# A change to a kernel

A Trainium2 kernel in raw Bass. Each change is traced through the code before it is run; then its result is given, and at the end why.

## The inputs

From the reference program:

~~~python
kernel_name = 'mk_rec_standalone_d1_rec_r8_69cc1f'
_drawn_inputs = setup_inputs
def setup_inputs(seed: int=0):
    np.random.seed(seed)
    _w = jnp.asarray
    def _rec_inputs():
        import jax
        import jax.numpy as jnp
        _rk = jax.random.key(seed)
        r_bottom_output = -0.000185639 + 0.999941 * jax.random.normal(jax.random.fold_in(_rk, 1), (2048, 27, 128), jnp.float32)
        r_bottom_mlp_output = -1.39393e-06 + 0.999914 * jax.random.normal(jax.random.fold_in(_rk, 2), (2048, 128), jnp.float32)
        return (r_bottom_output, r_bottom_mlp_output)
    r_bottom_output, r_bottom_mlp_output = _rec_inputs()
    def _L0_rec_setup():
        import jax, jax.numpy as jnp
        import numpy as np
        B, F, D = (4096, 27, 128)
        NUM_PAIRS = F * (F - 1) // 2
        NUM_INTER = D + NUM_PAIRS + 1
        MLP_SIZES = [1024, 1024, 512, 256]
        OUT_DIM = 1
        _TRIL_I, _TRIL_J = np.tril_indices(F, -1)
        def _interact(bottom_output, bottom_mlp_output):
            dots = jnp.einsum('bfd,bgd->bfg', bottom_output, bottom_output)
            pairs = dots[:, _TRIL_I, _TRIL_J]
            pad = jnp.zeros((bottom_mlp_output.shape[0], 1), bottom_mlp_output.dtype)
            return jnp.concatenate([bottom_mlp_output, pairs, pad], axis=1)
        key = jax.random.key(seed)
        ks = jax.random.split(key, 16)
        inp = {'bottom_output': jax.random.normal(ks[0], (B, F, D), jnp.float32), 'bottom_mlp_output': jax.random.normal(ks[1], (B, D), jnp.float32)}
        dims = [NUM_INTER] + MLP_SIZES
        k = 2
        for li in range(len(MLP_SIZES)):
            fan_in, fan_out = (dims[li], dims[li + 1])
            w = jax.random.normal(ks[k], (fan_out, fan_in), jnp.float32) / np.sqrt(fan_in)
            if li == 0:
                w = w.at[:, -1].set(0.0)
            inp[f'w{li}'] = w
            inp[f'b{li}'] = jnp.zeros((fan_out,), jnp.float32)
            k += 1
        inp['w_out'] = jax.random.normal(ks[k], (OUT_DIM, MLP_SIZES[-1]), jnp.float32) / np.sqrt(MLP_SIZES[-1])
        inp['b_out'] = jnp.zeros((OUT_DIM,), jnp.float32)
        return inp
    _L0_rec_all = _L0_rec_setup()
    _L0_rec_in = {k: v for k, v in _L0_rec_all.items() if k in ('w0', 'b0', 'w1', 'b1', 'w2', 'b2', 'w3', 'b3', 'w_out', 'b_out')}
    del _L0_rec_all
    return {'r_bottom_output': r_bottom_output, 'r_bottom_mlp_output': r_bottom_mlp_output, 'L0_rec_w0': _L0_rec_in['w0'], 'L0_rec_b0': _L0_rec_in['b0'], 'L0_rec_w1': _L0_rec_in['w1'], 'L0_rec_b1': _L0_rec_in['b1'], 'L0_rec_w2': _L0_rec_in['w2'], 'L0_rec_b2': _L0_rec_in['b2'], 'L0_rec_w3': _L0_rec_in['w3'], 'L0_rec_b3': _L0_rec_in['b3'], 'L0_rec_w_out': _L0_rec_in['w_out'], 'L0_rec_b_out': _L0_rec_in['b_out']}
def setup_inputs(seed=0):
    import zlib
    import numpy as np
    out = dict(_drawn_inputs(seed))
    spreads = {'L0_rec_b0': (0.0, 0.8),
     'L0_rec_b1': (0.0, 0.8),
     'L0_rec_b2': (0.0, 0.761),
     'L0_rec_b3': (0.0, 0.678)}
    factors = {}
    for name, (base, spread) in spreads.items():
        noise = np.random.default_rng([zlib.crc32(name.encode()), seed]).standard_normal(out[name].shape)
        drawn = base * np.exp(spread * noise) if base else spread * noise
        out[name] = jnp.asarray(drawn.astype(out[name].dtype))
    for name, factor in factors.items():
        out[name] = (out[name] * factor).astype(out[name].dtype)
    return out
~~~

## The kernel

This version passes the check below. Parts that the changes do not touch are left out, as marked.

~~~python
from contextlib import ExitStack
import concourse.bass as bass
from concourse import mybir
F32 = mybir.dt.float32
F32R = mybir.dt.float32r
ALU = mybir.AluOpType
ACT = mybir.ActivationFunctionType
BATCH, FEATS, DIM = 2048, 27, 128
PAIRS = FEATS * (FEATS - 1) // 2
LAYERS = [(DIM + PAIRS + 1, 1024), (1024, 1024), (1024, 512), (512, 256)]
P = 128
CHUNK = 256
CHUNKS = BATCH // CHUNK
GROUP = 4
RUN = CHUNK // GROUP
GROUP_ROWS = GROUP * FEATS
QUAD = 32
UNIT_GROUPS = 4
UNIT_COLS = UNIT_GROUPS * GROUP_ROWS
UNITS = RUN // UNIT_GROUPS
ROWS_RING = 8
K_TILES = [-(-k // P) for k, _ in LAYERS]
M_TILES = [m // P for _, m in LAYERS]
TILE0 = [sum(K_TILES[j] * M_TILES[j] for j in range(n)) for n in range(5)]
W0_GROUPS = TILE0[1] // 4
W_GROUPS = TILE0[4] // 4 + 1
W0_ALL, SMALL, W1_ALL = list(range(W0_GROUPS)), [W0_GROUPS], list(range(9, 25))
W2_ALL, W3_ALL = list(range(25, 33)), list(range(33, 35))
ORDER = W0_ALL + SMALL + W1_ALL + W2_ALL + W3_ALL
BEFORE_CHUNK = ORDER.index(W1_ALL[0])
HIGH, LOW, ALL = (0, 1), (2,), (0, 1, 2)
FIRST_SLOT = [sum(M_TILES[:n]) for n in range(4)]
SLOTS = sum(M_TILES)
LAST_LAYER = [(0, 0, 3, HIGH), (1, 0, 3, HIGH), (0, 3, 4, HIGH), (1, 3, 4, HIGH), (0, 0, 4, LOW), (1, 0, 4, LOW)]
ACC_RING, GRAM_RING, TURN_RING, UNIT_BANKS = 3, 4, 4, 2
XT_RING, UNIT_LAG = 4, 1
assert ACC_RING + 1 + GRAM_RING == 8
RING_OF = [n % 3 for n in range(SLOTS - 1)] + [1]
HOOK, FIRST_HOOK, UNITS_A_HOOK = 36, 6, 2
W1_HOOK, FIRST_UNIT = 2, 6
AHEAD, AHEAD_HOOK = 2, 48
AHEAD_UNITS = AHEAD * UNITS_A_HOOK
FULL_ROWS = 112
EARLY_SLOTS = 8
OUT_HOOK, EARLY_TILES = 1, 4
def groups_for(layer, m):
    first = ORDER.index([W0_ALL, W1_ALL, W2_ALL, W3_ALL][layer][0])
    return first + (m + 1) * K_TILES[layer] // 4
def slot_before(slot, first):
    def bank(of):
        return ACC_RING if first and of == ACC_RING else RING_OF[of % SLOTS]
    for of in range(slot - 1, -1 if first else slot - 1 - SLOTS, -1):
        if bank(of) == bank(slot):
            return of
    return None
def slot_of(layer, m):
    return FIRST_SLOT[layer] + m
PIECES = [(0, 9, 14, 0), (9, 4, 14, P), (13, 5, 13, P + 56), (18, 8, 13, 2 * P)]
PIECES_OF = [sum(q // P == t for _, _, _, q in PIECES) for t in range(3)]
BAND = [(q + i * nk, nk) for f, nf, nk, q in PIECES for i in range(nf)]
PAD_ROW, TILE_ROWS = 2 * P + 8 * 13, [9 * 14, 4 * 14 + 5 * 13, 8 * 13 + 1]
# ... lines 62 to 65 left out
        place = []
# ... lines 67 to 77 left out
ROW_RUNS = band_of_rows()
assert len({q + i * d for _, n, q, d in ROW_RUNS for i in range(n)}) == PAIRS
def unit_steps(n, ahead):
    steps = []
    for i in range(UNITS_A_HOOK):
        if n < UNITS // UNITS_A_HOOK:
            steps.append(("raw", ahead, n * UNITS_A_HOOK + i))
    for i in range(UNITS_A_HOOK):
        if n >= UNIT_LAG:
            steps.append(("gram", ahead, (n - UNIT_LAG) * UNITS_A_HOOK + i))
    return steps
UNIT_HOOKS = UNITS // UNITS_A_HOOK + UNIT_LAG
def first_steps():
    steps = []
    for u in range(0, UNITS + 2, 2):
        if u < UNITS:
            steps += [("turn", u), ("turn", u + 1)]
        if u:
            steps += [("early", u - 2), ("early", u - 1)]
    return steps + [("spill",), ("gather",), ("mlp",)] + [("weights", n) for n in range(BEFORE_CHUNK)]
def first_hooks():
    places = [FIRST_UNIT + 5 * i for i in range(UNIT_HOOKS)]
    hooks = [[] for _ in range(3 * sum(K_TILES[n] * M_TILES[n] for n in range(3)) // FIRST_HOOK)]
    for n in range(BEFORE_CHUNK, W_GROUPS):
        hooks[W1_HOOK + 2 * (n - BEFORE_CHUNK)].append(("weights", n))
    for u, place in enumerate(places):
        hooks[place] += unit_steps(u, 1)
    assert places[-1] < AHEAD_HOOK
    for n in range(AHEAD):
        hooks[AHEAD_HOOK + 6 * n] += unit_steps(n, 2)
    return hooks
def hooks_of(now, ahead):
    hooks = [unit_steps(n, 1) for n in range(AHEAD, UNIT_HOOKS)] if now else []
    if ahead:
        hooks += [[] for _ in range(len(hooks), 3 * TILE0[2] // HOOK)] + [unit_steps(n, 2) for n in range(AHEAD)]
    return hooks
def chunk_steps(now, ahead, first):
    steps, done = [], 0
    hooks = first_hooks() if first else hooks_of(now, ahead)
# ... lines 117 to 130 left out
                steps.append(("out",))
    if first:
        steps += [("mm", 0, m, 0, 1, ALL) for m in range(EARLY_TILES)]
        steps += [("pairs", 0)]
    for layer in range(3):
        for m in range(M_TILES[layer]):
            if (layer, m) == (2, 2) and now:
# ... lines 138 to 146 left out
def steps_of(c):
    fixed = isinstance(c, int)
    return chunk_steps(not (fixed and c == CHUNKS - 1), not (fixed and c >= CHUNKS - 2), fixed and c == 0)
def dlrm_program(nc, x, x_mlp, w0, b0, w1, b1, w2, b2, w3, b3, w_out, b_out, y):
    weights = [w0, w1, w2, w3]
    biases = [b0, b1, b2, b3]
    with ExitStack() as ctx:
        def sb(name, shape, dt=F32):
            return ctx.enter_context(nc.sbuf_tensor(name, shape, dt))
        def sem(name):
            return ctx.enter_context(nc.semaphore(name))
        def shared(*specs):
            with ExitStack() as inner:
                return [inner.enter_context(nc.sbuf_tensor(n, s, F32)) for n, s in specs]
        w_hi = sb("w_hi", [P, TILE0[4] * P], F32R)
        w_raw, = shared(("w_raw", [P, TILE0[4] * P]))
        w_lo = sb("w_lo", [P, TILE0[4] * P], F32R)
        x0 = sb("x0", [P, 4, 2, CHUNK], F32R)
        pairs = sb("pairs", [P, 3, CHUNK])
# ... lines 166 to 169 left out
        early_rows, = shared(("early_rows", [P, EARLY_SLOTS, UNIT_GROUPS, DIM]))
        h_b = sb("h_b", [P, 8, 2, CHUNK], F32R)
        rows = sb("rows", [P, ROWS_RING, UNIT_GROUPS, DIM])
        mlp_rows = sb("mlp_rows", [P, 2, P])
        xt = sb("xt", [P, XT_RING, UNIT_GROUPS, GROUP * QUAD])
        grams = sb("grams", [P, FEATS, RUN])
# ... lines 176 to 181 left out
        acc = ctx.enter_context(nc.psum_tensor("acc", [P, ACC_RING, 512], F32))
        side_ps = ctx.enter_context(nc.psum_tensor("side_ps", [P, 512], F32))
        gram_ps = ctx.enter_context(nc.psum_tensor("gram_ps", [P, GRAM_RING, 512], F32))
# ... lines 185 to 187 left out
        w1_loaded = [sem(f"w1_loaded{i}") for i in range(4)]
        w2_loaded = [sem(f"w2_loaded{i}") for i in range(2)]
        w3_loaded = sem("w3_loaded")
        early_loaded = [sem(f"early_loaded{i}") for i in range(UNITS)]
        rows_loaded = [sem(f"rows_loaded{i}") for i in range(ROWS_RING)]
        mlp_loaded = sem("mlp_loaded")
        ident_ready = sem("ident_ready")
        pairs_zeroed = sem("pairs_zeroed")
        xt_zeroed = sem("xt_zeroed")
        w_turned = sem("w_turned")
        w_hi_done = sem("w_hi_done")
        w_done = sem("w_done")
        turned = sem("turned")
        xt_done = sem("xt_done")
        gram_done = sem("gram_done")
        grams_done = sem("grams_done")
        spilled = sem("spilled")
        gathered = [sem(f"gathered{t}") for t in range(3)]
        pairs_hi_done = sem("pairs_hi_done")
        pairs_done = sem("pairs_done")
        filled = sem("filled")
# ... lines 209 to 228 left out
        blocks = nc.dram_tensor("blocks", (QUAD, FEATS, CHUNK), F32).ap()
        def split_count(c, slot):
            return c * FIRST_SLOT[3] + slot + 1
        def slot_count(c, slot):
            return c * SLOTS + slot + 1
        def acc_slot(c, slot):
            if isinstance(c, int) and c == 0 and slot == ACC_RING:
                return side_ps[:, 0:CHUNK]
            return acc[:, RING_OF[slot], 0:CHUNK]
        def turned_bank(u):
            return side_ps if u % TURN_RING == ACC_RING else acc[:, u % TURN_RING]
        mlp_bank = side_ps[:, 0:CHUNK]
        out_bank = side_ps[0:1, CHUNK:]
        def in_tile(layer, k, part):
            src = x0 if layer == 0 else h_b if layer == 2 else h_a
            return src[:, k, part, :]
        def weight(part, layer, m, k):
            t = TILE0[layer] + m * K_TILES[layer] + k
            return part[:, t * P:(t + 1) * P]
        def weight_bank(n):
            return gram_ps[:, n % GRAM_RING if n < BEFORE_CHUNK else UNIT_BANKS + n % 2, :]
        def raw_rows(n):
            k = 512 if n == 0 else LAYERS[n][0]
            return w_raw[:, TILE0[n] * P:TILE0[n + 1] * P].rearrange("p (m k) -> p m k", k=k)
        def samples(d, u, j, s):
            if isinstance(d, int) and d == 0:
                at = GROUP_ROWS * j + FEATS * s
                return xt[:, u % XT_RING].rearrange("p j n -> p (j n)")[:, at:at + QUAD]
            return xt[:, u % XT_RING, j, QUAD * s:QUAD * (s + 1)]
        def early_xt(u):
            return xt[:, u % XT_RING].rearrange("p j n -> p (j n)")[:, 0:UNIT_COLS].rearrange("p (q h) -> p q h", h=UNIT_GROUPS)
        def gram_found(d, u):
            bank = u % GRAM_RING if isinstance(d, int) and d == 0 else u % UNIT_BANKS
            return gram_ps[:, bank, 0:P].rearrange("p (j f) -> p j f", f=QUAD)[:, :, 0:FEATS]
        def gram_place(u):
            return grams[:, :, u * UNIT_GROUPS:(u + 1) * UNIT_GROUPS].rearrange("p g j -> p j g")
        def turned_cols(u):
            return turned_bank(u)[:, 0:UNIT_COLS].rearrange("p (h q) -> p q h", h=UNIT_GROUPS)
        def spill_quad(engine, s):
            engine.dma_start(blocks[:, :, s * RUN:(s + 1) * RUN], grams[QUAD * s:QUAD * (s + 1)]).then_inc(spilled, 16)
        def gather_piece(engine, f, nf, nk, q):
            src = bass.AP(blocks.tensor, ((FEATS + 1) * f + 1) * CHUNK, [[(FEATS + 1) * CHUNK, nf], [CHUNK, nk], [1, CHUNK]])
            engine.dma_start(pairs[q % P:q % P + nf * nk, q // P], src).then_inc(gathered[q // P], 16)
        def early_rows_of(u):
            if u < EARLY_SLOTS:
                return early_rows[:, u]
            u -= EARLY_SLOTS
            return rows[:, u]
        def tile_of_group(g):
            return 4 * (g if g < W0_GROUPS else g - 1)
        def cols(ap):
            return ap.rearrange("p (s i) -> p s i", s=GROUP)
        def by_sample(ap):
            return ap.rearrange("p (i s) -> p s i", s=GROUP)
        block = ctx.enter_context(nc.Block())
        @block.sync
        def _(sp):
            def load_early(u):
                sp.dma_start(early_rows_of(u)[0:FULL_ROWS], x_full[0, u]).then_inc(early_loaded[u], 16)
            def load_rows(d, u):
                if isinstance(d, int) and d == 1 and u < ROWS_RING:
                    sp.wait_ge(turned, EARLY_SLOTS + u + 1)
                else:
                    sp.wait_ge(xt_done, d * UNITS + u + 1 - ROWS_RING)
                r = u % ROWS_RING
                for q in range(DIM // QUAD):
                    dst = rows[QUAD * q:QUAD * (q + 1), r].rearrange("p j (a i) -> p (j a) i", i=QUAD)
                    if isinstance(d, int) and d == CHUNKS - 1:
                        n = FEATS if u == UNITS - 1 else QUAD
                        src = bass.AP(x.tensor, d * step_c + u * step_u + QUAD * q, [[DIM, n]] + block_dims)
                        sp.dma_start(dst[0:n], src).then_inc(rows_loaded[r], 16)
                    else:
                        sp.dma_start(dst, x_blocks[q][d, u]).then_inc(rows_loaded[r], 16)
            def load_weights(layer, w, m0, m1, loaded):
                sp.dma_start(raw_rows(layer)[:, m0:m1, :],
                             w.rearrange("(m p) k -> p m k", p=P)[:, m0:m1, :]).then_inc(loaded, 16)
            def spill(d, quads=range(GROUP)):
                sp.wait_ge(grams_done, d * UNITS + UNITS)
                for s in quads:
                    spill_quad(sp, s)
            def gather(d, pieces=PIECES):
                sp.wait_ge(spilled, (d + 1) * GROUP * 16)
                if isinstance(d, int) and d == 0:
                    sp.wait_ge(pairs_zeroed, 1)
                for piece in pieces:
                    gather_piece(sp, *piece)
            def load_mlp(d):
                sp.dma_start(mlp_rows[:, :, :], mlp_view[d]).then_inc(mlp_loaded, 16)
            def store_y(c):
                sp.wait_ge(out_drained, c + 1)
                sp.dma_start(y_view[c], y_row[:, :]).then_inc(y_stored, 16)
            def chunk(c):
                sp.wait_ge(mlp_turned, c + 1)
                load_mlp(c + 1)
                start = isinstance(c, int) and c == 0
                for u in range(ROWS_RING if start else ROWS_RING + AHEAD_UNITS, UNITS):
                    load_rows(c + 1, u)
                    if u == UNITS - 4 and not start:
                        store_y(c - 1)
                more = not (isinstance(c, int) and c == CHUNKS - 2)
                if more:
                    for u in range(ROWS_RING):
                        load_rows(c + 2, u)
                spill(c + 1)
                gather(c + 1)
                if more:
                    for u in range(ROWS_RING, ROWS_RING + AHEAD_UNITS):
                        load_rows(c + 2, u)
            w0_rows = w0.rearrange("(m p) k -> p m k", p=P)
            for u in range(UNITS):
                load_early(u)
            sp.dma_start(stage_w0[:, :, :], w0_rows).then_inc(w0_loaded, 16)
            load_mlp(0)
            r = 0
            for b, m in zip(biases + [w_out], M_TILES + [2]):
                src = b.rearrange("o (m p) -> (o m) p", p=P) if b is w_out else b.rearrange("(m p) -> m p", p=P)
                sp.dma_start(stage_small[r:r + m, :], src).then_inc(small_loaded, 16)
                r += m
            sp.dma_start(bout[:, :], b_out.rearrange("(o n) -> o n", o=1)).then_inc(small_loaded, 16)
            spill(0, (0, 1))
            gather(0, PIECES[0::2])
            for t in range(3):
                sp.wait_ge(gathered[t], 16 * PIECES_OF[t])
            load_weights(1, w1, 0, 2, w1_loaded[0])
            for u in range(ROWS_RING // 2):
                load_rows(1, u)
            for i in range(1, 4):
                load_weights(1, w1, 2 * i, 2 * i + 2, w1_loaded[i])
            for u in range(ROWS_RING // 2, ROWS_RING):
                load_rows(1, u)
            for i in range(2):
                load_weights(2, w2, 2 * i, 2 * i + 2, w2_loaded[i])
            load_weights(3, w3, 0, 2, w3_loaded)
            chunk(0)
            with sp.Fori(1, CHUNKS - 2) as c:
                chunk(c)
            chunk(CHUNKS - 2)
            store_y(CHUNKS - 2)
            store_y(CHUNKS - 1)
            sp.wait_ge(y_stored, 16 * CHUNKS)
        @block.gpsimd
        def _(pool):
            nc.gpsimd.memset(ident[:], 0.0).then_inc(ident_ready, 1)
            pool.wait_ge(ident_ready, 1)
            nc.gpsimd.affine_select(out=ident[:], in_=ident[:], compare_op=ALU.not_equal, fill=1.0, base=0,
                                    pattern=[[-1, P]], channel_multiplier=1).then_inc(ident_ready, 1)
            nc.gpsimd.memset(pairs[:], 0.0).then_inc(pairs_zeroed, 1)
            for t, n in enumerate(TILE_ROWS):
                nc.gpsimd.memset(raw_rows(0)[:, :, DIM + t * P + n:DIM + (t + 1) * P], 0.0)
            pool.wait_ge(w0_loaded, 16)
            ordered = raw_rows(0)[:, :, DIM:]
            for col, n, q, step in ROW_RUNS[0::2]:
                nc.gpsimd.tensor_copy(ordered[:, :, q:q + (n - 1) * step + 1:step], stage_w0[:, :, DIM + col:DIM + col + n])
            nc.gpsimd.tensor_copy(ordered[:, :, PAD_ROW:PAD_ROW + 1], stage_w0[:, :, DIM + PAIRS:]).then_inc(w0_in_order, 1)
            def split_low(c, layer, m):
                slot, h = slot_of(layer, m), h_b if layer == 1 else h_a
                pool.wait_ge(high_done, split_count(c, slot))
                nc.gpsimd.tensor_tensor(h[:, m, 1, :], h_full[:, slot % 2, :], h[:, m, 0, :].bitcast(F32),
                                        ALU.subtract).then_inc(split_done, 1)
            def chunk(c):
                for step in steps_of(c):
                    if step[0] == "mm":
                        _, layer, m, _, k1, parts = step
                        if k1 == K_TILES[layer] and 2 in parts and layer < 3:
                            split_low(c, layer, m)
            chunk(0)
            with pool.Fori(1, CHUNKS - 2) as c:
                chunk(c)
            chunk(CHUNKS - 2)
            chunk(CHUNKS - 1)
        @block.tensor
        def _(pe):
            def turn_weights(n):
                g, bank, ring = ORDER[n], weight_bank(n), GRAM_RING
                if n < ring:
                    pe.wait_ge(grams_done, UNITS + 1 - ring + n)
                elif n < BEFORE_CHUNK:
                    pe.wait_ge(w_done, n + 1 - ring)
                else:
                    pe.wait_ge(w_done, n - 1)
                if g == W0_GROUPS:
                    pe.wait_ge(small_loaded, 6 * 16)
                    last = nc.tensor.transpose(bank[:, 0:24], stage_small[0:24, :], ident[0:24, 0:24])
                    last.then_inc(w_turned, 1)
                    return
                if g < W0_GROUPS:
                    layer, m, part = 0, g, 0
                    if g == 0:
                        pe.wait_ge(w0_in_order, 2)
                        pe.wait_ge(w0_loaded, 16)
                else:
                    row, part = (g - W0_GROUPS - 1) // 2, (g - W0_GROUPS - 1) % 2
                    if row < 8:
                        layer, m, loaded = 1, row, w1_loaded[row // 2]
                    elif row < 12:
                        layer, m, loaded = 2, row - 8, w2_loaded[(row - 8) // 2]
                    else:
                        layer, m, part, loaded = 3, g - W3_ALL[0], 0, w3_loaded
                    if part == 0:
                        pe.wait_ge(loaded, 16)
                src = raw_rows(layer)[:, m, :]
                for k in range(4):
                    at = (4 * part + k) * P
                    cols_k = stage_w0[:, m, 0:DIM] if layer == 0 and k == 0 else src[:, at:at + P]
                    last = nc.tensor.transpose(bank[:, k * P:(k + 1) * P], cols_k, ident[:])
                last.then_inc(w_turned, 1)
            def turn_rows(u, src):
                for j in range(UNIT_GROUPS):
                    last = nc.tensor.transpose(turned_bank(u)[:, j * GROUP_ROWS:(j + 1) * GROUP_ROWS],
                                               src[0:GROUP_ROWS, j, :], ident[0:GROUP_ROWS, 0:GROUP_ROWS])
                last.then_inc(turned, 1)
            def turn_early(u):
                pe.wait_ge(early_loaded[u], 16)
                if u >= TURN_RING:
                    pe.wait_ge(xt_done, u + 1 - TURN_RING)
                turn_rows(u, early_rows_of(u))
            def gram(d, u):
                pe.wait_ge(xt_done, d * UNITS + u + 1)
                if isinstance(d, int) and d == 0 and u == 0:
                    pe.wait_ge(xt_zeroed, 1)
                if isinstance(d, int) and d == 0:
                    if u >= GRAM_RING:
                        pe.wait_ge(grams_done, u + 1 - GRAM_RING)
                elif isinstance(d, int) and d == 1 and u < UNIT_BANKS:
                    if u == 0:
                        pe.wait_ge(w_done, BEFORE_CHUNK)
                else:
                    pe.wait_ge(grams_done, d * UNITS + u + 1 - UNIT_BANKS)
                for j in range(UNIT_GROUPS):
                    for s in range(GROUP):
                        at, one = slice(QUAD * s, QUAD * (s + 1)), samples(d, u, j, s)
                        last = nc.tensor.matmul(gram_found(d, u)[at, j], one, one[:, 0:FEATS],
                                                start=True, stop=True, tile_position=(0, QUAD * s))
                last.then_inc(gram_done, 1)
            def turn_mlp(d):
                pe.wait_ge(mlp_loaded, (d + 1) * 16)
                if isinstance(d, int) and d == 0:
                    pe.wait_ge(xt_done, UNITS)
                else:
                    pe.wait_ge(mlp_done, d)
                if isinstance(d, int) and d == 1:
                    pe.wait_ge(w_done, W_GROUPS)
                for t in range(2):
                    last = nc.tensor.transpose(mlp_bank[:, t * P:(t + 1) * P], mlp_rows[:, t, :], ident[:])
                last.then_inc(mlp_turned, 1)
            def products(c, layer, m, k0, k1, parts):
                slot = slot_of(layer, m)
                if k0 == 0 and 0 in parts:
                    if isinstance(c, int) and c == 0:
                        pe.wait_ge(w_done, W0_GROUPS if layer == 0 and m >= 4 else groups_for(layer, m))
                    of = slot_before(slot, isinstance(c, int) and c == 0)
                    if of is not None:
                        pe.wait_ge(drained, slot_count(c, of))
                for k in range(k0, k1):
                    if layer == 0 and m == 0:
                        if k == 0:
                            pe.wait_ge(mlp_done, c + 1)
                        else:
                            pe.wait_ge(pairs_done if 2 in parts else pairs_hi_done, c * 3 + k)
                    if layer > 0 and m == 0:
                        pe.wait_ge(split_done if 2 in parts else high_done, split_count(c, slot_of(layer - 1, k)))
# ... lines 490 to 509 left out
            def chunk(c):
                for step in steps_of(c):
                    if step[0] == "mm":
                        products(c, *step[1:])
                    elif step[0] == "gram":
                        gram(c + step[1], step[2])
                    elif step[0] == "weights":
                        turn_weights(step[1])
                    elif step[0] == "out" and not (isinstance(c, int) and c == 0):
                        out_row(c - 1)
                    elif step[0] == "mlp":
                        turn_mlp(c + 1)
            pe.wait_ge(ident_ready, 2)
            for step in first_steps():
                if step[0] == "turn":
                    turn_early(step[1])
                elif step[0] == "early":
                    gram(0, step[1])
                elif step[0] == "weights":
                    turn_weights(step[1])
                elif step[0] == "mlp":
# ... lines 531 to 535 left out
        def _(act):
            def weights_hi(n):
                g, bank = ORDER[n], weight_bank(n)
                act.wait_ge(w_turned, n + 1)
                t = tile_of_group(g)
                if g == W0_GROUPS:
                    last = nc.scalar.activation(small_t[:], bank[:, 0:24], ACT.Copy)
                else:
                    last = nc.scalar.activation(w_hi[:, t * P:(t + 4) * P], bank, ACT.Copy)
                last.then_inc(w_hi_done, 1)
            def early_copy(u):
                act.wait_ge(turned, u + 1)
                if u >= XT_RING:
                    act.wait_ge(gram_done, u + 1 - XT_RING)
                nc.scalar.activation(early_xt(u), turned_cols(u), ACT.Copy).then_inc(xt_done, 1)
            def move_gram(d, u):
                act.wait_ge(gram_done, d * UNITS + u + 1)
                if u == 0:
                    act.wait_ge(spilled, d * GROUP * 16)
                nc.scalar.activation(gram_place(u), gram_found(d, u), ACT.Copy).then_inc(grams_done, 1)
            def drain(c, layer, m):
                slot = slot_of(layer, m)
                act.wait_ge(filled, slot_count(c, slot))
                if isinstance(c, int) and c == 0 and slot == 0:
                    act.wait_ge(w_hi_done, BEFORE_CHUNK)
                if slot >= 2:
                    act.wait_ge(split_done, split_count(c, slot) - 2)
                elif not (isinstance(c, int) and c == 0):
                    act.wait_ge(weighed, 2 * c - 1 + slot)
                nc.scalar.activation(h_full[:, slot % 2, :], acc_slot(c, slot), ACT.Relu,
                                     bias=small_t[:, slot:slot + 1]).then_inc(drained, 1)
            def mlp_hi(d):
                act.wait_ge(mlp_turned, d + 1)
                nc.scalar.activation(cols(x0[:, 0, 0, :]), by_sample(mlp_bank), ACT.Copy).then_inc(mlp_hi_done, 1)
            def pairs_hi(d):
                for t in range(3):
                    act.wait_ge(gathered[t], (d + 1) * 16 * PIECES_OF[t])
                    nc.scalar.activation(x0[:, 1 + t, 0, :], pairs[:, t, :], ACT.Copy).then_inc(pairs_hi_done, 1)
            def out_row(c):
                act.wait_ge(out_filled, c + 1)
                if not (isinstance(c, int) and c == 0):
                    act.wait_ge(y_stored, c * 16)
                nc.scalar.activation(by_sample(y_row[:, :]), cols(out_bank), ACT.Identity,
                                     bias=bout[:, :]).then_inc(out_drained, 1)
            def chunk(c):
                for step in steps_of(c):
                    if step[0] == "mm":
                        _, layer, m, _, k1, parts = step
                        if k1 == K_TILES[layer] and 2 in parts:
                            drain(c, layer, m)
                    elif step[0] == "gram":
                        move_gram(c + step[1], step[2])
                    elif step[0] == "weights":
                        weights_hi(step[1])
                    elif step[0] == "mlp":
                        mlp_hi(c + 1)
                    elif step[0] == "pairs":
                        pairs_hi(c + step[1])
                    elif step[0] == "out" and not (isinstance(c, int) and c == 0):
                        out_row(c - 1)
            for step in first_steps():
                if step[0] == "turn":
                    early_copy(step[1])
                elif step[0] == "spill":
                    act.wait_ge(grams_done, UNITS)
                    for s in (2, 3):
                        spill_quad(nc.scalar, s)
                elif step[0] == "gather":
                    act.wait_ge(spilled, GROUP * 16)
                    act.wait_ge(pairs_zeroed, 1)
                    for piece in PIECES[1::2]:
                        gather_piece(nc.scalar, *piece)
# ... lines 608 to 618 left out
        def _(dve):
            def weights_lo(n):
                g, bank = ORDER[n], weight_bank(n)
                dve.wait_ge(w_hi_done, n + 1)
                t = tile_of_group(g)
                if g == W0_GROUPS:
                    last = nc.vector.tensor_scalar(ones[:], ident[:, 0:1], 0.0, 1.0, ALU.mult, ALU.add)
                else:
                    a, b = t * P, (t + 4) * P
                    last = nc.vector.tensor_tensor(w_lo[:, a:b], bank, w_hi[:, a:b].bitcast(F32), ALU.subtract)
                last.then_inc(w_done, 1)
            def turn_raw(d, u):
                r = u % ROWS_RING
                dve.wait_ge(rows_loaded[r], ((d - 1) * (UNITS // ROWS_RING) + u // ROWS_RING + 1) * 64)
                dve.wait_ge(gram_done, d * UNITS + u + 1 - XT_RING)
                nc.vector.transpose(xt[:, u % XT_RING].rearrange("p j n -> p (j n)"),
                                    rows[:, r].rearrange("p j n -> p (j n)")).then_inc(xt_done, 1)
            def early_move(u):
                dve.wait_ge(gram_done, u + 1)
                nc.vector.tensor_copy(gram_place(u), gram_found(0, u)).then_inc(grams_done, 1)
            def order_w0():
                dve.wait_ge(w0_loaded, 16)
                ordered = raw_rows(0)[:, :, DIM:]
                for col, n, q, step in ROW_RUNS[1::2]:
                    last = nc.vector.tensor_copy(ordered[:, :, q:q + (n - 1) * step + 1:step], stage_w0[:, :, DIM + col:DIM + col + n])
                last.then_inc(w0_in_order, 1)
            def split_high(c, layer, m):
                slot, h = slot_of(layer, m), h_b if layer == 1 else h_a
                dve.wait_ge(drained, slot_count(c, slot))
                nc.vector.tensor_copy(h[:, m, 0, :], h_full[:, slot % 2, :]).then_inc(high_done, 1)
            def weigh(c, m):
                slot = slot_of(3, m)
                full, w = h_full[:, slot % 2, :], small_t[:, SLOTS + m:SLOTS + m + 1]
                dve.wait_ge(drained, slot_count(c, slot))
                if m == 0:
                    nc.vector.tensor_scalar(weighted[:], full, w, None, ALU.mult).then_inc(weighed, 1)
                    return
                dve.wait_ge(weighed, 2 * c + 1)
                nc.vector.scalar_tensor_tensor(weighted[:], full, w, weighted[:], ALU.mult,
                                               ALU.add).then_inc(weighed, 1)
                dve.wait_ge(weighed, 2 * c + 2)
                nc.vector.tensor_copy(h_a[:, 4, 0, :], weighted[:]).then_inc(summed_hi_done, 1)
                dve.wait_ge(summed_hi_done, c + 1)
                nc.vector.tensor_tensor(h_a[:, 4, 1, :], weighted[:], h_a[:, 4, 0, :].bitcast(F32),
                                        ALU.subtract).then_inc(summed_done, 1)
            def mlp_lo(d):
                dve.wait_ge(mlp_hi_done, d + 1)
                nc.vector.tensor_tensor(cols(x0[:, 0, 1, :]), by_sample(mlp_bank), cols(x0[:, 0, 0, :].bitcast(F32)),
                                        ALU.subtract).then_inc(mlp_done, 1)
            def pairs_lo(d):
                for t in range(3):
                    dve.wait_ge(pairs_hi_done, d * 3 + t + 1)
                    nc.vector.tensor_tensor(x0[:, 1 + t, 1, :], pairs[:, t, :], x0[:, 1 + t, 0, :].bitcast(F32),
                                            ALU.subtract).then_inc(pairs_done, 1)
            def chunk(c):
                for step in steps_of(c):
                    if step[0] == "mm":
                        _, layer, m, _, k1, parts = step
                        if k1 == K_TILES[layer] and 2 in parts:
                            if layer < 3:
                                split_high(c, layer, m)
                            elif not (isinstance(c, int) and c == CHUNKS - 1):
                                weigh(c, m)
                    elif step[0] == "raw":
                        turn_raw(c + step[1], step[2])
                    elif step[0] == "weights":
                        weights_lo(step[1])
                    elif step[0] == "mlp":
                        mlp_lo(c + 1)
                    elif step[0] == "pairs":
                        pairs_lo(c + step[1])
            nc.vector.memset(xt.rearrange("p r j n -> p r (j n)")[:, :, UNIT_COLS:UNIT_COLS + QUAD], 0.0).then_inc(xt_zeroed, 1)
            for step in first_steps():
                if step[0] == "early":
                    early_move(step[1])
                elif step[0] == "spill":
                    order_w0()
                elif step[0] == "weights":
# ... lines 697 to 704 left out
_INS = ['r_bottom_output', 'r_bottom_mlp_output', 'L0_rec_w0', 'L0_rec_b0', 'L0_rec_w1', 'L0_rec_b1', 'L0_rec_w2',
        'L0_rec_b2', 'L0_rec_w3', 'L0_rec_b3', 'L0_rec_w_out', 'L0_rec_b_out']
_OUTS = [((2048, 1), 'float32')]
def kernel(**inputs):
# ... lines 709 to 714 left out
    for name in _INS:
        a = _np.ascontiguousarray(inputs[name])
        arrays[f"in_{name}_dram"] = a
        args.append(nc.dram_tensor(f"in_{name}_dram", a.shape, _mybir.dt.from_np(a.dtype), kind="ExternalInput").ap())
    for i, (shape, dtype) in enumerate(_OUTS):
        dt = _mybir.dt.from_np(_np.dtype(dtype))
        args.append(nc.dram_tensor(f"out_{i}_dram", shape, dt, kind="ExternalOutput").ap())
# ... lines 722 to 725 left out
~~~

## The check

Each version is built for the chip and then run in the instruction-level simulator with its race detector on. The run must end, and the outputs must be finite and agree with the reference within bounds. A version can fail by a data race, a semaphore race, a deadlock, NaN or inf, wrong values, a read of memory that it has not written, or a refusal by the build. The simulator fills memory that was never written with NaN and refuses most reads of bytes that still belong to an earlier tile.

## Change 1, to the kernel above

~~~diff
--- before.py
+++ after.py
@@ -18,7 +18,7 @@
 UNIT_GROUPS = 4
 UNIT_COLS = UNIT_GROUPS * GROUP_ROWS
 UNITS = RUN // UNIT_GROUPS
-ROWS_RING = 8
+ROWS_RING = 4
 K_TILES = [-(-k // P) for k, _ in LAYERS]
 M_TILES = [m // P for _, m in LAYERS]
 TILE0 = [sum(K_TILES[j] * M_TILES[j] for j in range(n)) for n in range(5)]
@@ -32,16 +32,16 @@
 FIRST_SLOT = [sum(M_TILES[:n]) for n in range(4)]
 SLOTS = sum(M_TILES)
 LAST_LAYER = [(0, 0, 3, HIGH), (1, 0, 3, HIGH), (0, 3, 4, HIGH), (1, 3, 4, HIGH), (0, 0, 4, LOW), (1, 0, 4, LOW)]
-ACC_RING, GRAM_RING, TURN_RING, UNIT_BANKS = 3, 4, 4, 2
-XT_RING, UNIT_LAG = 4, 1
+ACC_RING, GRAM_RING, TURN_RING = 3, 4, 4
+XT_RING, XT_LAG, BURST, UNIT_BANKS = 8, 2, 4, 2
 assert ACC_RING + 1 + GRAM_RING == 8
 RING_OF = [n % 3 for n in range(SLOTS - 1)] + [1]
-HOOK, FIRST_HOOK, UNITS_A_HOOK = 36, 6, 2
-W1_HOOK, FIRST_UNIT = 2, 6
-AHEAD, AHEAD_HOOK = 2, 48
+HOOK, FIRST_HOOK, UNITS_A_HOOK, HOOKS_A_BURST = 36, 6, 2, 2
+GATHER_AT, W1_HOOK, FIRST_UNIT, LOAD_HOOKS = 4, 4, 8, (8, 20)
+AHEAD, AHEAD_HOOK = 2, 50
 AHEAD_UNITS = AHEAD * UNITS_A_HOOK
 FULL_ROWS = 112
-EARLY_SLOTS = 8
+EARLY_SLOTS, SHORT_LAG = 8, 2
 OUT_HOOK, EARLY_TILES = 1, 4
 def groups_for(layer, m):
     first = ORDER.index([W0_ALL, W1_ALL, W2_ALL, W3_ALL][layer][0])
@@ -82,22 +82,28 @@
     for i in range(UNITS_A_HOOK):
         if n < UNITS // UNITS_A_HOOK:
             steps.append(("raw", ahead, n * UNITS_A_HOOK + i))
-    for i in range(UNITS_A_HOOK):
-        if n >= UNIT_LAG:
-            steps.append(("gram", ahead, (n - UNIT_LAG) * UNITS_A_HOOK + i))
+    if n and n % HOOKS_A_BURST == 0:
+        for u in range((n - HOOKS_A_BURST) * UNITS_A_HOOK, n * UNITS_A_HOOK):
+            steps.append(("gram", ahead, u))
     return steps
-UNIT_HOOKS = UNITS // UNITS_A_HOOK + UNIT_LAG
+UNIT_HOOKS = UNITS // UNITS_A_HOOK + 1
 def first_steps():
     steps = []
-    for u in range(0, UNITS + 2, 2):
+    for u in range(UNITS + XT_LAG):
         if u < UNITS:
-            steps += [("turn", u), ("turn", u + 1)]
-        if u:
-            steps += [("early", u - 2), ("early", u - 1)]
-    return steps + [("spill",), ("gather",), ("mlp",)] + [("weights", n) for n in range(BEFORE_CHUNK)]
+            steps.append(("turn", u))
+        if 1 <= u <= SHORT_LAG:
+            steps.append(("early", u - 1))
+        elif u >= XT_LAG + SHORT_LAG:
+            steps.append(("early", u - XT_LAG))
+    steps += [("spill",), ("mlp",)] + [("weights", n) for n in range(BEFORE_CHUNK)]
+    steps.insert(steps.index(("weights", GATHER_AT)) + 1, ("gather",))
+    return steps
 def first_hooks():
     places = [FIRST_UNIT + 5 * i for i in range(UNIT_HOOKS)]
     hooks = [[] for _ in range(3 * sum(K_TILES[n] * M_TILES[n] for n in range(3)) // FIRST_HOOK)]
+    for n, place in enumerate(LOAD_HOOKS):
+        hooks[place].append(("load", 1 + n))
     for n in range(BEFORE_CHUNK, W_GROUPS):
         hooks[W1_HOOK + 2 * (n - BEFORE_CHUNK)].append(("weights", n))
     for u, place in enumerate(places):
@@ -131,7 +137,7 @@
                 steps.append(("out",))
     if first:
         steps += [("mm", 0, m, 0, 1, ALL) for m in range(EARLY_TILES)]
-        steps += [("pairs", 0)]
+        steps += [("pairs", 0), ("load", 0)]
     for layer in range(3):
         for m in range(M_TILES[layer]):
             if (layer, m) == (2, 2) and now:
@@ -193,7 +199,6 @@
         mlp_loaded = sem("mlp_loaded")
         ident_ready = sem("ident_ready")
         pairs_zeroed = sem("pairs_zeroed")
-        xt_zeroed = sem("xt_zeroed")
         w_turned = sem("w_turned")
         w_hi_done = sem("w_hi_done")
         w_done = sem("w_done")
@@ -250,22 +255,26 @@
         def raw_rows(n):
             k = 512 if n == 0 else LAYERS[n][0]
             return w_raw[:, TILE0[n] * P:TILE0[n + 1] * P].rearrange("p (m k) -> p m k", k=k)
-        def samples(d, u, j, s):
-            if isinstance(d, int) and d == 0:
-                at = GROUP_ROWS * j + FEATS * s
-                return xt[:, u % XT_RING].rearrange("p j n -> p (j n)")[:, at:at + QUAD]
-            return xt[:, u % XT_RING, j, QUAD * s:QUAD * (s + 1)]
         def early_xt(u):
             return xt[:, u % XT_RING].rearrange("p j n -> p (j n)")[:, 0:UNIT_COLS].rearrange("p (q h) -> p q h", h=UNIT_GROUPS)
-        def gram_found(d, u):
-            bank = u % GRAM_RING if isinstance(d, int) and d == 0 else u % UNIT_BANKS
-            return gram_ps[:, bank, 0:P].rearrange("p (j f) -> p j f", f=QUAD)[:, :, 0:FEATS]
+        early_grams = w_raw[0:GROUP_ROWS, TILE0[1] * P:TILE0[1] * P + GROUP_ROWS * RUN].rearrange("p (n i) -> p n i", i=RUN)
+        def early_group(u, j):
+            return xt[:, u % XT_RING].rearrange("p j n -> p (j n)")[:, GROUP_ROWS * j:GROUP_ROWS * (j + 1)]
+        def early_gram(u):
+            return gram_ps[0:GROUP_ROWS, u % GRAM_RING, 0:UNIT_COLS].rearrange("p (j n) -> p j n", j=UNIT_GROUPS)
+        def early_place(u):
+            return early_grams[:, :, u * UNIT_GROUPS:(u + 1) * UNIT_GROUPS].rearrange("p n j -> p j n")
+        def gram_found(u):
+            return gram_ps[:, u // BURST % UNIT_BANKS, :].rearrange("p (b f) -> p b f", f=QUAD)[:, :, 0:FEATS]
         def gram_place(u):
-            return grams[:, :, u * UNIT_GROUPS:(u + 1) * UNIT_GROUPS].rearrange("p g j -> p j g")
+            return grams[:, :, u * UNIT_GROUPS:(u + BURST) * UNIT_GROUPS].rearrange("p g b -> p b g")
         def turned_cols(u):
             return turned_bank(u)[:, 0:UNIT_COLS].rearrange("p (h q) -> p q h", h=UNIT_GROUPS)
         def spill_quad(engine, s):
             engine.dma_start(blocks[:, :, s * RUN:(s + 1) * RUN], grams[QUAD * s:QUAD * (s + 1)]).then_inc(spilled, 16)
+        def spill_early(engine, s):
+            at = slice(FEATS * s, FEATS * (s + 1))
+            engine.dma_start(blocks[0:FEATS, :, s * RUN:(s + 1) * RUN], early_grams[at, at]).then_inc(spilled, 16)
         def gather_piece(engine, f, nf, nk, q):
             src = bass.AP(blocks.tensor, ((FEATS + 1) * f + 1) * CHUNK, [[(FEATS + 1) * CHUNK, nf], [CHUNK, nk], [1, CHUNK]])
             engine.dma_start(pairs[q % P:q % P + nf * nk, q // P], src).then_inc(gathered[q // P], 16)
@@ -273,7 +282,7 @@
             if u < EARLY_SLOTS:
                 return early_rows[:, u]
             u -= EARLY_SLOTS
-            return rows[:, u]
+            return rows[:, u] if u < ROWS_RING else early_rows[:, u - ROWS_RING]
         def tile_of_group(g):
             return 4 * (g if g < W0_GROUPS else g - 1)
         def cols(ap):
@@ -284,6 +293,8 @@
         @block.sync
         def _(sp):
             def load_early(u):
+                if u >= EARLY_SLOTS + ROWS_RING:
+                    sp.wait_ge(turned, u - EARLY_SLOTS - ROWS_RING + 1)
                 sp.dma_start(early_rows_of(u)[0:FULL_ROWS], x_full[0, u]).then_inc(early_loaded[u], 16)
             def load_rows(d, u):
                 if isinstance(d, int) and d == 1 and u < ROWS_RING:
@@ -299,13 +310,13 @@
                         sp.dma_start(dst[0:n], src).then_inc(rows_loaded[r], 16)
                     else:
                         sp.dma_start(dst, x_blocks[q][d, u]).then_inc(rows_loaded[r], 16)
-            def load_weights(layer, w, m0, m1, loaded):
-                sp.dma_start(raw_rows(layer)[:, m0:m1, :],
-                             w.rearrange("(m p) k -> p m k", p=P)[:, m0:m1, :]).then_inc(loaded, 16)
             def spill(d, quads=range(GROUP)):
                 sp.wait_ge(grams_done, d * UNITS + UNITS)
                 for s in quads:
-                    spill_quad(sp, s)
+                    if isinstance(d, int) and d == 0:
+                        spill_early(sp, s)
+                    else:
+                        spill_quad(sp, s)
             def gather(d, pieces=PIECES):
                 sp.wait_ge(spilled, (d + 1) * GROUP * 16)
                 if isinstance(d, int) and d == 0:
@@ -349,16 +360,8 @@
             gather(0, PIECES[0::2])
             for t in range(3):
                 sp.wait_ge(gathered[t], 16 * PIECES_OF[t])
-            load_weights(1, w1, 0, 2, w1_loaded[0])
-            for u in range(ROWS_RING // 2):
+            for u in range(ROWS_RING):
                 load_rows(1, u)
-            for i in range(1, 4):
-                load_weights(1, w1, 2 * i, 2 * i + 2, w1_loaded[i])
-            for u in range(ROWS_RING // 2, ROWS_RING):
-                load_rows(1, u)
-            for i in range(2):
-                load_weights(2, w2, 2 * i, 2 * i + 2, w2_loaded[i])
-            load_weights(3, w3, 0, 2, w3_loaded)
             chunk(0)
             with sp.Fori(1, CHUNKS - 2) as c:
                 chunk(c)
@@ -377,7 +380,7 @@
                 nc.gpsimd.memset(raw_rows(0)[:, :, DIM + t * P + n:DIM + (t + 1) * P], 0.0)
             pool.wait_ge(w0_loaded, 16)
             ordered = raw_rows(0)[:, :, DIM:]
-            for col, n, q, step in ROW_RUNS[0::2]:
+            for col, n, q, step in ROW_RUNS[0::3] + ROW_RUNS[1::3]:
                 nc.gpsimd.tensor_copy(ordered[:, :, q:q + (n - 1) * step + 1:step], stage_w0[:, :, DIM + col:DIM + col + n])
             nc.gpsimd.tensor_copy(ordered[:, :, PAD_ROW:PAD_ROW + 1], stage_w0[:, :, DIM + PAIRS:]).then_inc(w0_in_order, 1)
             def split_low(c, layer, m):
@@ -442,22 +445,24 @@
                 if u >= TURN_RING:
                     pe.wait_ge(xt_done, u + 1 - TURN_RING)
                 turn_rows(u, early_rows_of(u))
+            def gram_early(u):
+                pe.wait_ge(xt_done, u + 1)
+                if u >= GRAM_RING:
+                    pe.wait_ge(grams_done, u + 1 - GRAM_RING)
+                for j in range(UNIT_GROUPS):
+                    last = nc.tensor.matmul(early_gram(u)[:, j], early_group(u, j), early_group(u, j), start=True, stop=True)
+                last.then_inc(gram_done, 1)
             def gram(d, u):
                 pe.wait_ge(xt_done, d * UNITS + u + 1)
-                if isinstance(d, int) and d == 0 and u == 0:
-                    pe.wait_ge(xt_zeroed, 1)
-                if isinstance(d, int) and d == 0:
-                    if u >= GRAM_RING:
-                        pe.wait_ge(grams_done, u + 1 - GRAM_RING)
-                elif isinstance(d, int) and d == 1 and u < UNIT_BANKS:
+                if isinstance(d, int) and d == 1 and u < BURST * UNIT_BANKS:
                     if u == 0:
                         pe.wait_ge(w_done, BEFORE_CHUNK)
-                else:
-                    pe.wait_ge(grams_done, d * UNITS + u + 1 - UNIT_BANKS)
+                elif u % BURST == 0:
+                    pe.wait_ge(grams_done, d * UNITS + u - BURST * (UNIT_BANKS - 1))
                 for j in range(UNIT_GROUPS):
                     for s in range(GROUP):
-                        at, one = slice(QUAD * s, QUAD * (s + 1)), samples(d, u, j, s)
-                        last = nc.tensor.matmul(gram_found(d, u)[at, j], one, one[:, 0:FEATS],
+                        at, one = slice(QUAD * s, QUAD * (s + 1)), xt[:, u % XT_RING, j, QUAD * s:QUAD * (s + 1)]
+                        last = nc.tensor.matmul(gram_found(u)[at, u % BURST * UNIT_GROUPS + j], one, one[:, 0:FEATS],
                                                 start=True, stop=True, tile_position=(0, QUAD * s))
                 last.then_inc(gram_done, 1)
             def turn_mlp(d):
@@ -466,8 +471,6 @@
                     pe.wait_ge(xt_done, UNITS)
                 else:
                     pe.wait_ge(mlp_done, d)
-                if isinstance(d, int) and d == 1:
-                    pe.wait_ge(w_done, W_GROUPS)
                 for t in range(2):
                     last = nc.tensor.transpose(mlp_bank[:, t * P:(t + 1) * P], mlp_rows[:, t, :], ident[:])
                 last.then_inc(mlp_turned, 1)
@@ -524,7 +527,7 @@
                 if step[0] == "turn":
                     turn_early(step[1])
                 elif step[0] == "early":
-                    gram(0, step[1])
+                    gram_early(step[1])
                 elif step[0] == "weights":
                     turn_weights(step[1])
                 elif step[0] == "mlp":
@@ -548,11 +551,22 @@
                 if u >= XT_RING:
                     act.wait_ge(gram_done, u + 1 - XT_RING)
                 nc.scalar.activation(early_xt(u), turned_cols(u), ACT.Copy).then_inc(xt_done, 1)
-            def move_gram(d, u):
-                act.wait_ge(gram_done, d * UNITS + u + 1)
+            def move_grams(d, u):
+                act.wait_ge(gram_done, d * UNITS + u + BURST)
                 if u == 0:
                     act.wait_ge(spilled, d * GROUP * 16)
-                nc.scalar.activation(gram_place(u), gram_found(d, u), ACT.Copy).then_inc(grams_done, 1)
+                nc.scalar.activation(gram_place(u), gram_found(u), ACT.Copy).then_inc(grams_done, BURST)
+            def load_weights(layer, w, m0, m1, loaded):
+                nc.scalar.dma_start(raw_rows(layer)[:, m0:m1, :],
+                                    w.rearrange("(m p) k -> p m k", p=P)[:, m0:m1, :]).then_inc(loaded, 16)
+            def load_late(n):
+                if n < 2:
+                    for i in (2 * n, 2 * n + 1):
+                        load_weights(1, w1, 2 * i, 2 * i + 2, w1_loaded[i])
+                else:
+                    for i in range(2):
+                        load_weights(2, w2, 2 * i, 2 * i + 2, w2_loaded[i])
+                    load_weights(3, w3, 0, 2, w3_loaded)
             def drain(c, layer, m):
                 slot = slot_of(layer, m)
                 act.wait_ge(filled, slot_count(c, slot))
@@ -583,8 +597,10 @@
                         _, layer, m, _, k1, parts = step
                         if k1 == K_TILES[layer] and 2 in parts:
                             drain(c, layer, m)
-                    elif step[0] == "gram":
-                        move_gram(c + step[1], step[2])
+                    elif step[0] == "gram" and step[2] % BURST == BURST - 1:
+                        move_grams(c + step[1], step[2] + 1 - BURST)
+                    elif step[0] == "load":
+                        load_late(step[1])
                     elif step[0] == "weights":
                         weights_hi(step[1])
                     elif step[0] == "mlp":
@@ -599,7 +615,7 @@
                 elif step[0] == "spill":
                     act.wait_ge(grams_done, UNITS)
                     for s in (2, 3):
-                        spill_quad(nc.scalar, s)
+                        spill_early(nc.scalar, s)
                 elif step[0] == "gather":
                     act.wait_ge(spilled, GROUP * 16)
                     act.wait_ge(pairs_zeroed, 1)
@@ -635,11 +651,11 @@
                                     rows[:, r].rearrange("p j n -> p (j n)")).then_inc(xt_done, 1)
             def early_move(u):
                 dve.wait_ge(gram_done, u + 1)
-                nc.vector.tensor_copy(gram_place(u), gram_found(0, u)).then_inc(grams_done, 1)
+                nc.vector.tensor_copy(early_place(u), early_gram(u)).then_inc(grams_done, 1)
             def order_w0():
                 dve.wait_ge(w0_loaded, 16)
                 ordered = raw_rows(0)[:, :, DIM:]
-                for col, n, q, step in ROW_RUNS[1::2]:
+                for col, n, q, step in ROW_RUNS[2::3]:
                     last = nc.vector.tensor_copy(ordered[:, :, q:q + (n - 1) * step + 1:step], stage_w0[:, :, DIM + col:DIM + col + n])
                 last.then_inc(w0_in_order, 1)
             def split_high(c, layer, m):
@@ -687,7 +703,6 @@
                         mlp_lo(c + 1)
                     elif step[0] == "pairs":
                         pairs_lo(c + step[1])
-            nc.vector.memset(xt.rearrange("p r j n -> p r (j n)")[:, :, UNIT_COLS:UNIT_COLS + QUAD], 0.0).then_inc(xt_zeroed, 1)
             for step in first_steps():
                 if step[0] == "early":
                     early_move(step[1])
~~~

### Trace

1. The diff in order.
- Constants: ROWS_RING 8→4, XT_RING 4→8, BURST=4, new hook places.
- `unit_steps`: grams in bursts of four. `first_steps`: new early order, gather moved behind weights 4. New "load" steps.
- `xt_zeroed`, its memset and `samples` go.
- New `early_grams` view in `w_raw`, 108x108 early Grams, `spill_early`.
- `gram_found`/`gram_place` cover 16 blocks of a bank.
- `early_rows_of` and `load_early` reuse slots 0..3.
- Weight loads move from SP to the ACT queue. ROW_RUNS is split by thirds.
- `turn_mlp` loses its wait on `w_done`. `move_grams` increments by 4.

2. Space. `rows` drops 4 slots of 2 KiB per partition and `xt` gains 4 of 2 KiB, so the net is zero. `early_grams` is a view: columns 4096 to 4096+108*64=11008, inside layer 1's raw region, which ends at 96*128=12288.

3. Early rows. Units 0..7 go to `early_rows`, 8..11 to `rows[0..3]`, 12..15 to `early_rows[0..3]`. Unit 12 waits `turned >= 1`, unit 15 waits `turned >= 4`, exactly the old readers of those slots. `load_rows(1,u)` for u<4 waits `turned >= 9+u`, the reader of `rows[u]`. `early_rows` precedes `h_b` in the allocation and may share its bytes; `h_b` is first written by layer 1's splits, long after the turns.

4. Early order. Iteration u emits turn u; early 0 and 1 come at u=1,2, nothing at u=3, then early u-2 from u=4 to 17, giving 2..15. All sixteen appear once. Does it block? Turn 4 waits `xt_done >= 1`; early 4 waits `grams_done >= 1`; ACT's copy 8 waits `gram_done >= 1`. Each was issued earlier. Copy 15 waits `gram_done >= 8`: unit 7 is issued at iteration 9, so no cycle.

5. Early operands. `early_group` is 108 columns of the 432 that `early_copy` writes, so the 32-column overhang that the deleted memset covered is no longer read. The matmul has K=128, M=108, N=108, and its bank holds 432 of 512 columns. The Trainium skill's PSUM page says `first_mm` clears bits and not data; each of the four groups is a single matmul, so sharing the bank loses nothing.

6. Early values. Group j, sample s sits at rows and columns 27s..27s+26. `early_place(u)` puts it at samples u*4+j. `spill_early` writes `blocks[0:27, :, 64s:64s+64]`, the same element the quadrant form wrote. Does a gather read rows 27..31 of `blocks`? The last piece reaches flat row 28*25+1+12=713, below 27*27=729. No.

7. `early_grams` against its aliases. `w_lo` may share `w_raw`. `weights_lo` 0..7 writes columns 0..4095 only. Layer 1 loads overwrite the grams: `load(0)` follows `pairs(0)` on ACT, and ACT has already run `act.wait_ge(spilled, GROUP * 16)`, the full count of all four spills. Pool's memsets are in layer 0's region. This closes.

8. Gather on ACT now follows `weights_hi(4)`. PE's weights wait `grams_done >= 13+n`, then `w_done >= n-3`, and `w0_in_order >= 2`, produced by Pool and by DVE after its early moves. None depends on the gather. SP's wait on `gathered` therefore ends. The three ROW_RUNS slices cover each run once, and each engine's last copy carries its increment.

9. Late loads. Weights n sits at hook 4+2(n-9). Row 4 of w1 is n=17, hook 20; its load is at hook 8. w2 begins at n=25, hook 36; its load is at hook 20. Each load has its own semaphore. Before layer 1 m=0 (about hook 16) n=10 is needed, at hook 6; before layer 2 m=3 (about hook 60), n=32, at hook 50. Last weight hook is 54, unit hooks 8..48, ahead hooks 50 and 56, all below 64.

10. Bursts. n=2,4,6,8 emit units 0-3, 4-7, 8-11, 12-15. Raw u waits `gram_done >= 16d+u-7`: raw 8,9 at n=4 need units 0,1, issued at n=2; raw 12,13 at n=6 need 4,5, issued at n=4; raw 14,15 need 6,7. For (1,0) the wait is 9, the last early user of slot 0. No cycle.

11. Banks. Burst u//4%2 uses banks 0 and 1; late weights use 2 and 3. For d=1, `w_done >= 9` frees 0 and 1. At d=1 u=8, `grams_done >= 20` is sixteen early plus the first burst. At d=2 u=0, 28 means burst 8..11 of d=1 left bank 0. The ACT copy has [128,16,27] on both sides and reads written columns only.

12. Is an increment of 4 sound? The Trainium skill's key constraints state compute semaphores go by 1, as a general constraint; no printed line shows a refusal of a larger value. Every wait is on a count reached only after the whole burst, so the values agree. A small build risk remains.

13. Rows ring. `rows_loaded` target is ((d-1)*4+u//4+1)*64, four DMAs per load. SP chunk 0 loads (1,4..15), then (2,0..3), waiting at most for (1,15) turned; spill and gather follow; then (2,4..7) wait for (2,0..3), the ahead raws. Later chunks start at u=8, needing unit 4. `store_y(c-1)` still comes after u=12, which needs only raw 8. The last unit's 27-row load leaves earlier written rows beneath it.

14. The removed `w_done >= W_GROUPS`. What did it cover? Side bank slot 3 is drained before slot 7's product, whose `drained >= 5` includes it. Layer 3 m=1 itself waits `w_done >= 35` in chunk 0. Loop chunks follow that in PE order. Nothing is left uncovered in printed code.

15. Reuse of `grams`, `blocks`, `pairs`. `move_grams(d,0)` waits `spilled >= 64d`. `spill(1)` follows SP's waits on `gathered`. DVE's `pairs_lo` precedes later raws on its queue, and those lead to the next `grams_done`. band_of_rows, chunk_steps, kernel, out_row and products are partly left out; the placement of hooks and of the mlp step there is not assumed.

16. Weighing: no wait was found short, and no cycle. The riskiest new access is the w1 load over `early_grams`, closed by `act.wait_ge(spilled, GROUP * 16)`. What remains is the increment of 4 and the unseen hook lines. The forecast is a pass.

Verdict before the run: it passes the check (chance of passing: 84 in 100).

### Result

The version passed the check.

## Why change 1 passed

A near version was refused by the build:

~~~text
AssertionError: matmul: the stationary operand (lhsT) lowers to [[4096, 128], [27, 4], [1, 32]], which must be a [K, M] pattern with exactly one free dimension (got 3 dims including the partition dim); slice or rearrange lhsT so its free dims merge (the compiler back end: "RHS AP can only have one free dimension")
  line 765, in kernel: dlrm_program(nc, *args)
  line 407, in dlrm_program: @block.tensor
  line 543, in _: gram_early(step[1])
  line 463, in gram_early: last = nc.tensor.matmul(gram_ps[:, u % GRAM_RING, j * GROUP_ROWS:(j + 1) * GROUP_ROWS], held, moving,
~~~

From that version to this one (the hunks that bear on the fault; 12 others are left out):

~~~diff
--- before.py
+++ after.py
@@ -262,15 +258,11 @@
         def early_xt(u):
             return xt[:, u % XT_RING].rearrange("p j n -> p (j n)")[:, 0:UNIT_COLS].rearrange("p (q h) -> p q h", h=UNIT_GROUPS)
+        early_grams = w_raw[0:GROUP_ROWS, TILE0[1] * P:TILE0[1] * P + GROUP_ROWS * RUN].rearrange("p (n i) -> p n i", i=RUN)
         def early_group(u, j):
-            at = u % XT_RING * UNIT_GROUPS * P + GROUP_ROWS * j
-            return (bass.AP(xt, at, [[XT_RING * UNIT_GROUPS * P, P], [FEATS, GROUP], [1, QUAD]]),
-                    bass.AP(xt, at, [[XT_RING * UNIT_GROUPS * P, P], [1, GROUP_ROWS]]))
-        def quad_of(s):
-            return slice(QUAD * s, QUAD * s + FEATS)
-        def early_gram(u, s):
-            found = gram_ps[quad_of(s), u % GRAM_RING, 0:UNIT_COLS].rearrange("p (j n) -> p j n", j=UNIT_GROUPS)
-            return found[:, :, FEATS * s:FEATS * (s + 1)]
-        def early_place(u, s):
-            return grams[quad_of(s), :, u * UNIT_GROUPS:(u + 1) * UNIT_GROUPS].rearrange("p g j -> p j g")
+            return xt[:, u % XT_RING].rearrange("p j n -> p (j n)")[:, GROUP_ROWS * j:GROUP_ROWS * (j + 1)]
+        def early_gram(u):
+            return gram_ps[0:GROUP_ROWS, u % GRAM_RING, 0:UNIT_COLS].rearrange("p (j n) -> p j n", j=UNIT_GROUPS)
+        def early_place(u):
+            return early_grams[:, :, u * UNIT_GROUPS:(u + 1) * UNIT_GROUPS].rearrange("p n j -> p j n")
         def gram_found(u):
             return gram_ps[:, u // BURST % UNIT_BANKS, :].rearrange("p (b f) -> p b f", f=QUAD)[:, :, 0:FEATS]
@@ -454,13 +448,8 @@
             def gram_early(u):
                 pe.wait_ge(xt_done, u + 1)
-                if u == 0:
-                    pe.wait_ge(xt_zeroed, 1)
                 if u >= GRAM_RING:
-                    pe.wait_ge(early_moved, u + 1 - GRAM_RING)
                     pe.wait_ge(grams_done, u + 1 - GRAM_RING)
                 for j in range(UNIT_GROUPS):
-                    held, moving = early_group(u, j)
-                    last = nc.tensor.matmul(gram_ps[:, u % GRAM_RING, j * GROUP_ROWS:(j + 1) * GROUP_ROWS], held, moving,
-                                            start=True, stop=True)
+                    last = nc.tensor.matmul(early_gram(u)[:, j], early_group(u, j), early_group(u, j), start=True, stop=True)
                 last.then_inc(gram_done, 1)
             def gram(d, u):
~~~

The likeliest place to break is the early Gram matmul, which now takes four samples as one stationary operand. The message gives the rule: lhsT must be "a [K, M] pattern with exactly one free dimension".

The near version built its stationary operand by hand as `[[XT_RING * UNIT_GROUPS * P, P], [FEATS, GROUP], [1, QUAD]]`. That lowers to the printed `[[4096, 128], [27, 4], [1, 32]]`: four overlapping windows of 32 columns, 27 apart. They give 128 outputs at quadrant starts but cannot merge into one dimension. The build refused it at `gram_early`.

This version passes `early_group(u, j)` twice. It is the slice `[:, GROUP_ROWS * j:GROUP_ROWS * (j + 1)]`, 108 adjacent columns with one free dimension.

The price is that sample s lands on partitions 27s to 27s+26, not from partition 32s. `early_move` copies all 108 partitions starting at 0 into `early_place(u)`, and `spill_early` picks the diagonal block with `early_grams[at, at]` by DMA. The buffer lies over layer 1's raw weights. Their late load comes after ACT's `act.wait_ge(spilled, GROUP * 16)`, the full count of the four spills.

The trace in hindsight. The forecast was right. Steps 5 to 7 carry it: operand, placement and the alias on `w_raw`. Step 5 gave K=128, M=108, N=108 but never tested how many free dimensions the stationary operand has, the rule the near version broke. The recounted numbers hold: 4096 to 11008 below 12288, flat row 713 below 729, 20 and 28 for the bursts, last weight hook 54 of 64. No step fails in its conclusion, but step 5 gives the overhang as 32 columns: the memset zeroed 32, and the old reads reached only 5 of them (405 + 32 = 437 against 432). Steps 9, 10, 13 and 15 lean on hook and "pairs" placement inside the partly left-out `chunk_steps`. The result settles, for build and simulator, step 12's doubt about `then_inc(grams_done, BURST)` and step 16's about the unseen lines; the chip was not run.

To carry over. When several small matmuls are merged into one, check that the stationary operand still lowers to one free dimension beside the partitions, then follow the changed output partitions through every copy and DMA that reads them.
